# A change to a kernel

A Trainium2 kernel in raw Bass. Each change is traced through the code before it is run; then its result is given, and at the end why.

## The kernel

This version passes the check below. Parts that the changes do not touch are left out, as marked.

~~~python
import concourse.bass as bass
from concourse import mybir
from contextlib import ExitStack
F32 = mybir.dt.float32
I32 = mybir.dt.int32
BF16 = mybir.dt.bfloat16
ALU = mybir.AluOpType
ACT = mybir.ActivationFunctionType
AX = mybir.AxisListType.X
P = 128
B, S, D = 8, 256, 128
HALVES = S // P
ROW = S * D // P
# ... lines 14 to 26 left out
def row(b, n=ROW, at=0):
    return bass.ds(b * n + at, n if at == 0 else n)
def half(b, t):
    return bass.ds(b * ROW + t * D, D)
class Steps:
    def __init__(self, eng, sem, turn, per_turn):
        self.eng, self.sem, self.turn, self.per_turn, self.n = eng, sem, turn, per_turn, 0
# ... lines 34 to 39 left out
class Shared:
    def __init__(self, sem):
        self.sem, self.kept, self.turns = sem, {}, {}
    def take(self, stage, names, turns):
        if stage not in self.kept:
            self.kept[stage], self.turns[stage] = [self.sem(stage + "_" + n) for n in names], 0
        before = self.turns[stage]
        self.turns[stage] += turns
        return self.kept[stage], before
class Chip:
    pass
def allocate(nc, ctx):
    c = Chip()
    def sb(name, shape, dt=F32):
        return ctx.enter_context(nc.sbuf_tensor(name, shape, dt))
    c.X = sb("X", [P, B * ROW])
    c.Y = sb("Y", [P, B * ROW])
    c.ident = sb("ident", [P, P])
    c.identb = sb("identb", [P, P], BF16)
    c.causal = sb("causal", [P, P], BF16)
    c.bands = sb("bands", [P, 2 * P + WINDOW], BF16)
    c.shift = sb("shift", [P, P])
    c.carry = sb("carry", [P, P])
    c.headmask = sb("headmask", [P, P])
    c.headcol = sb("headcol", [P, NH])
    c.iota8 = sb("iota8", [P, HALVES, EXPERTS])
    c.neg_half = sb("neg_half", [P, 64])
    c.stats = sb("stats", [P, HALVES, 6])
    c.mv = sb("mv", [P, HALVES, 2])
    c.vareps = sb("vareps", [P, 32])
    c.rstd = sb("rstd", [P, 32])
    c.xn = sb("xn", [P, HALVES, D])
    c.xT = sb("xT", [P, S])
    c.next_row = sb("next_row", [P, HALVES, D])
    c.next_rowT = sb("next_rowT", [P, S])
# ... lines 75 to 81 stand in the diff
    c.probsT = sb("probsT", [P, 2, 512])
    c.recip = sb("recip", [P, 2, 32])
    c.ctx = sb("ctx", [P, HALVES, INNER])
    c.ctx2 = sb("ctx2", [P, HALVES, INNER])
    c.raw = sb("raw", [P, 4, 512])
    c.ctxT = sb("ctxT", [P, 8, S])
    c.wA = sb("wA", [P, 3 * INNER])
    c.wB = sb("wB", [P, 8 * D])
    c.wC = sb("wC", [P, 2 * FF])
    c.wD = sb("wD", [P, 3 * D])
    c.rope = sb("rope", [P, 4, HALVES, 2 * DH])
    c.ropes = sb("ropes", [P, 4, HALVES, DH])
    c.scl = sb("scl", [P, 4, DH])
    c.cols = sb("cols", [P, 32])
    c.colsA = sb("colsA", [P, 8 * DEPTH])
    c.rows = sb("rows", [P, 4, D])
    c.big = sb("big", [P, 2 * EXPERTS * 512])
    c.sq = sb("sq", [P, 2, 512])
    c.turnA = sb("turnA", [P, 2, 512])
    c.turnB = sb("turnB", [P, 2, 512])
    c.qk = sb("qk", [P, HALVES, 2, INNER])
    c.ss = sb("ss", [P, HALVES, 32])
    c.rs = sb("rs", [P, 3, HALVES, 32])
    c.v1 = sb("v1", [P, HALVES, D + 4])
    c.kvblock = sb("kvblock", [P, D + NH])
    c.hT = sb("hT", [P, 3, S])
    c.onehotT = sb("onehotT", [EXPERTS, S])
    c.bottom = sb("bottom", [EXPERTS, D])
    c.ints = sb("ints", [P, 64], I32)
    c.newton = sb("newton", [P, 3, 64])
    c.small = sb("small", [P, 16, HALVES * EXPERTS])
    c.bank = [ctx.enter_context(nc.psum_tensor(f"bank{i}", [P, 512], F32)) for i in range(8)]
    return c
def setup(nc, sem, c, io):
    loaded, zeroed, built = sem("x_loaded"), sem("consts_zeroed"), sem("consts_built")
    with nc.Block() as block:
        @block.sync
        def _(sp):
            for b in range(B):
                sp.dma_start(c.X[:, b * ROW:(b + 1) * ROW].rearrange("p (t d) -> p t d", t=HALVES),
                             io["x"][b].rearrange("(t p) d -> p t d", p=P)).then_inc(loaded, 16)
            sp.dma_start(c.headmask[:, :], io["headmask"]).then_inc(loaded, 16)
            sp.dma_start(c.headcol[:, :], io["headcol"]).then_inc(loaded, 16)
            sp.wait_ge(loaded, 16 * (B + 2))
        @block.vector
        def _(v):
            for tile, value in ((c.ident, 0.0), (c.identb, 0.0), (c.causal, 0.0), (c.bands, 0.0),
                                (c.shift, 0.0), (c.carry, 0.0), (c.neg_half, -0.5)):
                last = v.memset(tile[:, :], value)
            v.memset(c.V[:, :, :, :], 1.0)
            v.memset(c.xT[:, :], 0.0)
            v.memset(c.v1[:, :, :], 1.0)
            v.memset(c.hT[:, :, :], 1.0)
            last = v.memset(c.probsT[:, :, :], 0.0)
            last.then_inc(zeroed, 1)
        @block.gpsimd
        def _(pool):
            pool.wait_ge(zeroed, 1)
            def where(tile, n, keep, base, mult, step, fill):
                return pool.affine_select(out=tile, in_=tile, pattern=[[step, n]], compare_op=keep, fill=fill,
                                          base=base, channel_multiplier=mult)
            where(c.ident[:, :], P, ALU.not_equal, 0, 1, -1, 1.0)
            where(c.identb[:, :], P, ALU.not_equal, 0, 1, -1, 1.0)
            where(c.shift[:, :], P, ALU.not_equal, 1, 1, -1, 1.0)
            where(c.carry[:, :], P, ALU.not_equal, 1 - P, 1, -P, 1.0)
            where(c.causal[:, :], P, ALU.is_ge, 0, 1, -1, MASKED)
            first_half, second_half = c.bands[:, 0:P], c.bands[:, P:2 * P + WINDOW]
            where(first_half, P, ALU.is_ge, 0, 1, -1, MASKED)
            other = where(second_half, P + WINDOW, ALU.is_ge, WINDOW, 1, -1, MASKED)
            other.then_inc(built, 1)
            pool.wait_ge(built, 1)
            where(first_half, P, ALU.is_ge, WINDOW, -1, 1, MASKED)
            where(second_half, P + WINDOW, ALU.is_ge, 0, -1, 1, MASKED)
            pool.iota(c.small[:, 0, :].bitcast(I32), pattern=[[0, HALVES], [1, EXPERTS]], base=0,
                      channel_multiplier=0).then_inc(built, 1)
            pool.wait_ge(built, 2)
            pool.tensor_copy(c.iota8[:, :, :], c.small[:, 0, :].bitcast(I32).rearrange("p (t e) -> p t e", t=HALVES))
LN_STEPS = 2
class Norm:
    def __init__(self, c, src, gain=None, stage="norm", turns=B, bank=6):
        self.c, self.src, self.gain, self.bank = c, src, gain, c.bank[bank]
# ... lines 163 to 165 left out
    def source(self, b, t):
        if self.src is None:
            return self.c.xn[:, t, :]
        return self.src[:, half(b, t)]
    def vector(self, v, b, step, turn=None):
        c, turn = self.c, (b if turn is None else turn) + self.before
# ... lines 172 to 180 left out
        for t in range(HALVES):
            last = v.tensor_scalar(c.xn[:, t, :], self.source(b, t), c.mv[:, t, 0:1], c.rstd[:, t:t + 1],
                                   ALU.subtract, ALU.mult)
        last.then_inc(self.xn_ready, 1)
    def pool(self, g, turn):
        c, turn = self.c, turn + self.before
        g.wait_ge(self.var_ready, turn + 1)
        g.tensor_tensor(c.rstd[:, 0:HALVES], c.vareps[:, 0:HALVES], c.neg_half[:, 0:HALVES],
# ... lines 189 to 192 left out
    def transpose(self, pe, turn):
        c, turn = self.c, turn + self.before
        pe.wait_ge(self.xn_ready, turn + 1)
        for t in range(HALVES):
            last = pe.transpose(self.bank[:, t * P:(t + 1) * P], c.xn[:, t, :], c.ident[:, :])
# ... lines 198 to 201 left out
        c, turn = self.c, turn + self.before
# ... lines 203 to 208 left out
class Core:
# ... lines 210 to 218 left out
        self.at, n = [], 0
# ... lines 220 to 225 left out
    def scores(self, pe, turn, h):
        c = self.c
        out = c.bank[h % 2]
        at = 0
        for t in range(HALVES):
            q, k = self.operands(h)
            first = self.blocks[t][0]
            k0 = first[0] * P + first[1]
# ... lines 234 to 246 left out
        for i, (t, kt, k0, kn, at) in enumerate(self.at):
# ... lines 248 to 266 left out
        turn = turn + self.before
# ... lines 268 to 279 left out
        c, H, turn = self.c, self.heads, turn + self.before
# ... lines 281 to 304 left out
    def normalise(self, v, turn, group):
# ... lines 306 to 311 left out
        for t in range(HALVES):
            dst = c.ctx[:, t, group * n * (w - 1):(group + 1) * n * (w - 1)].rearrange("p (h w) -> p h w", h=n)
            last = v.tensor_tensor(dst, src[:, t, :, 0:w - 1],
                                   rec[:, t, :].unsqueeze(2).broadcast_to((P, n, w - 1)), ALU.mult)
        last.then_inc(self.ctx_ready, 1)
    def scalar(self, a, turn):
        c, H, turn = self.c, self.heads, turn + self.before
# ... lines 319 to 331 left out
class NarrowHeads:
# ... lines 333 to 340 left out
        self.at = (0, self.span[0])
# ... lines 342 to 378 left out
        c, turn = self.c, turn + self.before
# ... lines 380 to 394 left out
    def pick_q(self, v, turn, h):
        c = self.c
        v.tensor_scalar(c.qT[:, 1 + h % 4, :], c.qT[:, 0, :], c.headcol[:, h:h + 1], None,
                        ALU.mult).then_inc(self.q_alone, 1)
    def vector(self, v, turn):
        c, turn = self.c, turn + self.before
# ... lines 401 to 415 left out
        for t in range(HALVES):
            last = v.tensor_copy(c.ctx[:, t, 0:D].rearrange("p (h d) -> p h d", h=NH),
                                 rec[:, t, :].unsqueeze(2).broadcast_to((P, NH, HD)))
# ... lines 419 to 421 left out
        v.tensor_tensor(c.ctxT[:, 0, :], c.bank[4][:, 0:S], c.ctxT[:, 1, :], ALU.mult).then_inc(self.ctxT_ready, 1)
# ... lines 423 to 431 left out
        c, turn = self.c, turn + self.before
# ... lines 433 to 513 left out
def add_rows(v, step, x, b, more, bias=None):
    first = v.tensor_tensor(x[:, row(b)], x[:, row(b)], more, ALU.add)
    if bias is None:
        return first
    step.after(first)
    halves = x[:, row(b)].rearrange("p (t d) -> p t d", t=HALVES)
    return v.tensor_tensor(halves, halves, bias.unsqueeze(1).broadcast_to((P, HALVES, D)), ALU.add)
NEWTON_STEPS = 11
def rsqrt(v, step, c, x, y, part=None):
    n = x.shape[-1]
    ints, a, b, y2 = c.ints[:, 0:n], c.newton[:, 0, 0:n], c.newton[:, 1, 0:n], c.newton[:, 2, 0:n]
    if part != 1:
        step.after(v.tensor_scalar(ints, x.bitcast(I32), 1, None, ALU.logical_shift_right))
        step.after(v.tensor_scalar(a.bitcast(I32), ints, -1.0, MAGIC, ALU.mult, ALU.add))
    newton = ((a, b), (b, a), (a, y))
    for src, dst in newton if part is None else (newton[0:1], newton[1:])[part]:
        step.after(v.tensor_tensor(y2, src, src, ALU.mult))
        step.after(v.scalar_tensor_tensor(out=y2, in0=y2, scalar=-0.5, in1=x, op0=ALU.mult, op1=ALU.mult))
        step.after(v.scalar_tensor_tensor(out=dst, in0=y2, scalar=1.5, in1=src, op0=ALU.add, op1=ALU.mult))
def experts(nc, sem, c, name, io, x, gated):
# ... lines 534 to 551 left out
    def over(col):
        return col.unsqueeze(2).broadcast_to((P, HALVES, EXPERTS))
    with nc.Block() as block:
# ... lines 555 to 620 left out
        def _(a):
            a.wait_ge(loaded, all_loaded)
            a.activation(c.cols[:, 30:31], c.neg_half[:, 0:1], ACT.Silu if gated else ACT.Relu)
# ... lines 624 to 643 left out
        def _(v):
            v.wait_ge(loaded, all_loaded)
            def hottest(step, src, top_k, dst):
                step.after(v.tensor_reduce(top_k, src, AX, ALU.max))
                step.after(v.tensor_tensor(equal, src, over(top_k), ALU.is_equal))
                step.after(v.scalar_tensor_tensor(out=cand, in0=equal, scalar=-float(EXPERTS), in1=c.iota8[:, :, :],
                                                  op0=ALU.mult, op1=ALU.add))
                step.after(v.tensor_reduce(top[:, 5, :], cand, AX, ALU.min))
                step.after(v.tensor_tensor(dst, cand, over(top[:, 5, :]), ALU.is_equal))
            with v.Fori(0, B) as b:
# ... lines 654 to 657 left out
                if gated:
                    step.after(v.tensor_copy(logits, psum))
                    hottest(step, logits, top[:, 0, :], best1)
                    step.after(v.scalar_tensor_tensor(out=rest, in0=best1, scalar=MASKED, in1=logits, op0=ALU.mult,
# ... lines 662 to 665 left out
                    step.after(v.tensor_scalar(top[:, 4, :], top[:, 3, :], 0.5, 0.5, ALU.mult, ALU.add))
                    step.after(v.tensor_scalar(top[:, 5, :], top[:, 3, :], -0.5, 0.5, ALU.mult, ALU.add))
                    step.after(v.tensor_tensor(weight, best1, over(top[:, 4, :]), ALU.mult))
                    step.after(v.tensor_tensor(tmp, best2, over(top[:, 5, :]), ALU.mult))
                    step.after(v.tensor_tensor(weight, weight, tmp, ALU.add))
                    share = weight
                else:
                    step.after(v.tensor_tensor(logits, psum, c.rows[:, 0, 0:EXPERTS].unsqueeze(1)
                                               .broadcast_to((P, HALVES, EXPERTS)), ALU.add))
# ... lines 675 to 680 left out
                def gather(e):
                    v.wait_ge(down_in_psum, b * EXPERTS + e + 1)
                    src = c.bank[4 + e % 2]
                    for t in range(HALVES):
                        part, acc = src[:, t * D:(t + 1) * D], c.ctx[:, t, 0:D]
                        if e == 0:
                            last = v.tensor_scalar(acc, part, share[:, t, e:e + 1], None, ALU.mult)
                        else:
                            last = v.scalar_tensor_tensor(out=acc, in0=part, scalar=share[:, t, e:e + 1], in1=acc,
                                                          op0=ALU.mult, op1=ALU.add)
                    last.then_inc(acc_done, 1)
                    v.wait_ge(acc_done, b * EXPERTS + e + 1)
                for e in range(EXPERTS):
                    if gated:
# ... lines 695 to 697 left out
                        v.tensor_tensor(hidden[:, e % 2, :], c.sq[:, e % 2, :], c.bank[2 * (e % 2) + 1][:, :],
                                        ALU.mult).then_inc(hidden_ready, 1)
# ... lines 700 to 702 left out
                halves = x[:, row(b)].rearrange("p (t d) -> p t d", t=HALVES)
                step.after(v.tensor_tensor(halves, halves, c.ctx[:, :, 0:D], ALU.add))
                if not gated:
                    v.wait_ge(bias_in_psum, b + 1)
                    step.after(v.tensor_tensor(x[:, row(b)], x[:, row(b)], c.bank[7][:, S:2 * S], ALU.add))
# ... lines 708 to 710 left out
def linear_attention(nc, sem, c, name, io, x):
# ... lines 712 to 724 left out
    with nc.Block() as block:
# ... lines 726 to 764 left out
        def _(a):
            a.activation(c.cols[:, 30:31], c.neg_half[:, 0:1], ACT.Exp)
# ... lines 767 to 774 left out
        def _(v):
            v.wait_ge(loaded, 64)
            with v.Fori(0, B) as b:
# ... lines 778 to 793 left out
                v.tensor_tensor(c.kvblock[:, 0:D], c.bank[3][:, 0:D], c.headmask[:, :], ALU.mult)
                v.tensor_scalar(c.kvblock[:, D:D + NH], c.headcol[:, :], c.bank[3][:, D:D + 1], None,
                                ALU.mult).then_inc(kv_ready, 1)
# ... lines 797 to 801 left out
                for t in range(HALVES):
                    last = v.tensor_tensor(c.ctx[:, t, 0:D].rearrange("p (h d) -> p h d", h=NH),
                                           num[:, t, 0:D].rearrange("p (h d) -> p h d", h=NH),
                                           den[:, t, :].unsqueeze(2).broadcast_to((P, NH, HD)), ALU.mult)
# ... lines 806 to 809 left out
def rotary_attention(nc, sem, c, name, io, x):
# ... lines 811 to 818 left out
    with nc.Block() as block:
# ... lines 820 to 844 left out
        def _(a):
            a.activation(c.cols[:, 30:31], c.neg_half[:, 0:1], ACT.Exp)
# ... lines 847 to 857 left out
        def _(v):
            v.wait_ge(loaded, 32)
            with v.Fori(0, B) as b:
# ... lines 861 to 874 left out
                halves = x[:, row(b)].rearrange("p (t d) -> p t d", t=HALVES)
                v.tensor_tensor(halves, halves, c.ctx[:, :, 0:D], ALU.add)
                step.end()
def rotate(v, src, straight, crossed, n, width, cos, sin):
# ... lines 879 to 881 left out
    def each(t):
        return t.unsqueeze(1).broadcast_to((P, n, t.shape[-1]))
    v.tensor_tensor(straight, src, each(cos), ALU.mult)
    v.tensor_tensor(crossed[:, :, 0:h], src[:, :, h:width], each(sin[:, 0:h]), ALU.mult)
    return v.tensor_tensor(crossed[:, :, h:width], src[:, :, 0:h], each(sin[:, h:width]), ALU.mult)
def latent_attention(nc, sem, c, name, io, x):
# ... lines 888 to 898 left out
    with nc.Block() as block:
# ... lines 900 to 936 left out
        def _(a):
            a.activation(c.cols[:, 30:31], c.neg_half[:, 0:1], ACT.Exp)
# ... lines 939 to 949 left out
        def _(v):
# ... lines 951 to 953 left out
            v.tensor_tensor(tiles[:, 8, :], c.bank[0][:, 3 * D:4 * D], c.headmask[:, :],
                            ALU.mult).then_inc(value_ready, 1)
            v.tensor_tensor(blocks[:, 0:3 * D].rearrange("p (n d) -> p n d", n=3),
                            c.bank[0][:, 0:3 * D].rearrange("p (n d) -> p n d", n=3),
                            c.headmask[:, :].unsqueeze(1).broadcast_to((P, 3, D)), ALU.mult)
            v.wait_ge(value_in_psum, 1)
            v.tensor_tensor(blocks[:, 3 * D:4 * D], c.bank[1][:, 0:D], c.headmask[:, :],
                            ALU.mult).then_inc(blocks_ready, 1)
            with v.Fori(0, B) as b:
# ... lines 963 to 970 left out
                step.after(v.tensor_scalar(ss, ss, 1.0 / HD, RMS_EPS, ALU.mult, ALU.add))
                rsqrt(v, step, c, ss, c.rs[:, 0, :, :].rearrange("p t h -> p (t h)"))
                for t in range(HALVES):
                    last = v.tensor_tensor(c.turnA[:, t, 0:2 * D].rearrange("p (h d) -> p h d", d=HD),
                                           c.bank[t][:, 0:2 * D].rearrange("p (h d) -> p h d", d=HD),
                                           c.rs[:, 0, t, :].unsqueeze(2).broadcast_to((P, 2 * NH, HD)), ALU.mult)
                step.after(last)
                for t in range(HALVES):
                    for which in range(2):
                        src = c.turnA[:, t, which * D:(which + 1) * D].rearrange("p (h d) -> p h d", d=HD)
                        dst = qk[:, t, 0] if which == 0 else src
                        last = v.tensor_tensor(dst, src, c.rows[:, 0, which * HD:(which + 1) * HD].unsqueeze(1)
                                               .broadcast_to((P, NH, HD)), ALU.mult)
# ... lines 984 to 993 left out
                v.tensor_tensor(x[:, row(b)], x[:, row(b)], c.bank[7][:, 0:S], ALU.add)
                step.end()
def norm_rows(nc, c):
    (var_ready, rstd_ready, step_v), before = c.shared.take("rows", ("var_ready", "rstd_ready", "steps"), B)
    with nc.Block() as block:
        @block.gpsimd
        def _(g):
            with g.Fori(0, B) as b:
                g.wait_ge(var_ready, before + b + 1)
                g.tensor_tensor(c.rstd[:, 0:HALVES], c.vareps[:, 0:HALVES], c.neg_half[:, 0:HALVES],
                                ALU.pow).then_inc(rstd_ready, 1)
        @block.vector
        def _(v):
            with v.Fori(0, B) as b:
                step = Steps(v, step_v, before + b, LN_STEPS)
                for t in range(HALVES):
                    last = v.bn_stats(c.stats[:, t, :], c.X[:, half(b, t)])
                step.after(last)
                v.memset(c.vareps[:, 30:31], 0.0)
                for t in range(HALVES):
                    last = v.bn_aggr(c.mv[:, t, :], c.stats[:, t, :])
                step.after(last)
                v.tensor_scalar(c.vareps[:, 0:HALVES], c.mv[:, :, 1], LN_EPS, None, ALU.add).then_inc(var_ready, 1)
                v.wait_ge(rstd_ready, before + b + 1)
                for t in range(HALVES):
                    v.tensor_scalar(c.Y[:, half(b, t)], c.X[:, half(b, t)], c.mv[:, t, 0:1], c.rstd[:, t:t + 1],
                                    ALU.subtract, ALU.mult)
                step.end()
def add_back(nc, c):
    with nc.Block() as block:
        @block.vector
        def _(v):
            v.tensor_tensor(c.X[:, :], c.X[:, :], c.Y[:, :], ALU.add)
QK_CHUNKS = 4
CHUNKS = 3 * INNER // 512
ROTATED = HALVES * QK_CHUNKS
CHUNK_ORDER = [(0, 0), (0, 4), (0, 1), (0, 2), (0, 5), (0, 3), (1, 0), (1, 4), (1, 1), (1, 2), (1, 5), (1, 3)]
QK_ORDER = [x for x in CHUNK_ORDER if x[1] < QK_CHUNKS]
PE_XT_SLOT, PE_CHUNK_SLOT = 0, 1
PE_CHUNK_SLOTS = {1 + j // 2: [j - j % 2, j - j % 2 + 1] for j in range(HALVES * CHUNKS)}
ACT_CHUNK_SLOTS = {1 + k: v for k, v in PE_CHUNK_SLOTS.items()}
DVE_ROTATE_SLOTS = {3: (0,), 4: (1, 2), 5: (3,), 6: (4,), 7: (5, 6), 8: (7,)}
DVE_RSQRT_SLOT = 9
PE_CTXT_SLOTS = {8: (0, 1), 9: (2, 3)}
COPY_CTXT_SLOTS = {9: (0, 1), 10: (2, 3)}
COPY_LAST_SLOT = 10
# ... lines 1040 to 1046 stand in the diff
SPAN = (P, P + WINDOW)
AT = (0, P)
FIRST_KEY = (0, P - WINDOW)
GROUPS_OF_2 = NH // 2
def windowed_transformers(nc, sem, c, name, io):
    w = io[name]
    names = ("attn_weights", "ff_weights", "tables_loaded", "tables_ready", "attn_added", "ff_added", "steps",
             "row_copied", "rowT_in_psum", "xT_ready", "chunk_in_psum", "chunk_copied", "chunk_squared",
             "straight_ready", "chunk_rotated", "sum_ready", "rs_ready", "first_half_scaled", "second_half_scaled", "qkT_in_psum",
             "qT_copied", "kT_copied", "scores_ready", "negmax_ready", "probs_ready", "probsT_in_psum",
             "probsT_ready", "ctx_in_psum", "recip_ready", "ctx_ready", "ctxT_in_psum", "ctxT_by_scalar",
             "ctxT_by_vector", "out_in_psum", "shifted_in_psum", "shifted_ready", "kept_ready", "ff_in_psum",
             "gelu_ready", "hidden_ready", "ff_out_in_psum", "ff_steps")
    s = Chip()
    (s.attn_weights, s.ff_weights, tables_loaded, s.tables_ready, s.attn_added, s.ff_added, s.steps,
     s.row_copied, s.rowT_in_psum, s.xT_ready, s.chunk_in_psum, s.chunk_copied, s.chunk_squared,
     s.straight_ready, s.chunk_rotated, s.sum_ready, s.rs_ready, s.first_half_scaled, s.second_half_scaled, s.qkT_in_psum,
     s.qT_copied, s.kT_copied, s.scores_ready, s.negmax_ready, s.probs_ready, s.probsT_in_psum,
     s.probsT_ready, s.ctx_in_psum, s.recip_ready, s.ctx_ready, s.ctxT_in_psum, s.ctxT_by_scalar,
     s.ctxT_by_vector, s.out_in_psum, s.shifted_in_psum, s.shifted_ready, s.kept_ready, s.ff_in_psum,
     s.gelu_ready, s.hidden_ready, s.ff_out_in_psum, ff_steps) = [sem(name + "_" + n) for n in names]
    ff_norm = Norm(c, None, (c.cols[:, 0:1], c.cols[:, 1:2]), "window_norm", 0, 4)
    wqkv, wo = c.wA[:, :], c.wB[:, :]
    w1, w2 = c.wC[:, :], c.wD[:, :]
    n_attn, n_ff = 16 * 3, 16 * 3
    vn, tn = HALVES * NH * (DH + 1), 8 * S
    V = (c.V, c.big[:, 0:vn].rearrange("p (t h e) -> p t h e", t=HALVES, h=NH))
    qT = (c.qT, c.big[:, vn:vn + tn].rearrange("p (k s) -> p k s", k=8))
    kT = (c.kT, c.big[:, vn + tn:vn + 2 * tn].rearrange("p (k s) -> p k s", k=8))
    ctx = (c.ctx, c.ctx2)
    at = vn + 2 * tn
    hT = (c.hT, c.big[:, at:at + 3 * S].rearrange("p (k s) -> p k s", k=3))
# ... lines 1079 to 1081 left out
    def scale(eng, t, w0, w1):
        n = (w1 - w0) * NH
        both = c.qk[:, t, w0:w1, :].rearrange("p w (h d) -> p (w h) d", d=DH)
        return eng.tensor_tensor(both, both, c.rs[:, 0, t, w0 * NH:w1 * NH].unsqueeze(2).broadcast_to((P, n, DH)),
                                 ALU.mult)
# ... lines 1087 to 1103 left out
        for (tq, tk, k0, kn, at, to) in blocks:
            last = pe.transpose(c.bank[2 + h % 2][0:kn, to:to + P], c.probs[:, h % 2, at:at + kn], c.ident[:, :])
        last.then_inc(s.probsT_in_psum, 1)
    def pe_weigh(pe, turn, j, h, first):
        group, w = h // 2, DH + 1
        pe.wait_ge(s.probsT_ready, turn * NH + h + 1)
        if h % 2 == 0 and not (first and group < 2):
            pe.wait_ge(s.ctx_ready, turn * GROUPS_OF_2 + group - 1)
        if h == 2 and first:
# ... lines 1113 to 1122 left out
    def pe_prepare(pe, q, slot, alone=False, start=False):
        if slot == PE_XT_SLOT:
            pe.wait_ge(s.row_copied, q + 1)
# ... lines 1126 to 1130 left out
            for t in range(HALVES):
                last = pe.transpose(c.bank[6][:, t * P:(t + 1) * P], c.next_row[:, t, :], c.ident[:, :])
            last.then_inc(s.rowT_in_psum, 1)
        for i in PE_CHUNK_SLOTS.get(slot, ()):
# ... lines 1135 to 1141 left out
        for i in PE_QKT_SLOTS.get(slot, ()):
# ... lines 1143 to 1157 left out
    def pe_finish(pe, turn, j, slot, alone=False):
        for i in PE_CTXT_SLOTS.get(slot, ()):
# ... lines 1160 to 1170 left out
            last.then_inc(s.ctxT_in_psum, 1)
        if slot == PE_OUT_SLOT:
            pe.wait_ge(s.ctxT_by_scalar, (turn + 1) * 2)
            pe.wait_ge(s.ctxT_by_vector, (turn + 1) * 2)
            for t in range(HALVES):
                for k in range(8):
                    last = pe.matmul(c.bank[7][:, t * D:(t + 1) * D], c.ctxT[:, k, t * P:(t + 1) * P],
                                     wo[:, k * D:(k + 1) * D], start=(k == 0), stop=(k == 7))
            last.then_inc(s.out_in_psum, 1)
    def pe_window(pe, turn, j, first=False, last=False):
        for h in range(NH):
            pe_turn_probs(pe, turn, h)
            if h + 2 < NH:
                pe_scores(pe, turn, j, h + 2)
            elif not last:
                pe_scores(pe, turn + 1, 1 - j, h + 2 - NH)
            if h >= 1:
                pe_weigh(pe, turn, j, h - 1, first)
            elif not first:
                pe_weigh(pe, turn - 1, 1 - j, NH - 1, False)
            if not first:
                pe_finish(pe, turn - 1, 1 - j, h, last)
            if not last:
                pe_prepare(pe, turn + 1, h, False, first)
        if last:
            pe_weigh(pe, turn, j, NH - 1, False)
            pe_shift(pe, turn - (B - 1), 0)
            for slot in range(NH):
                pe_finish(pe, turn, j, slot, True)
            ff_norm.transpose(pe, turn - (B - 1))
# ... lines 1201 to 1208 stand in the diff
                g.wait_ge(s.chunk_copied, q * len(CHUNK_ORDER) + CHUNK_ORDER.index((t, k)) + 1)
                if m >= 2:
                    g.wait_ge(s.sum_ready, q * ROTATED + m - 1)
                cos = c.ropes[:, 2 * (k // 2), t, :].unsqueeze(1).broadcast_to((P, 8, DH))
                g.tensor_tensor(c.turnA[:, m % 2, :].rearrange("p (h d) -> p h d", h=8),
                                c.raw[:, m % 4, :].rearrange("p (h d) -> p h d", h=8), cos,
                                ALU.mult).then_inc(s.straight_ready, 1)
            if m >= 1:
                t, k = QK_ORDER[m - 1]
                g.wait_ge(s.straight_ready, q * ROTATED + m)
                g.wait_ge(s.chunk_rotated, q * ROTATED + m)
                g.tensor_tensor(c.qk[:, t, k // 2, (k % 2) * 512:(k % 2) * 512 + 512], c.turnA[:, (m - 1) % 2, :],
                                c.turnB[:, (m - 1) % 2, :], ALU.add).then_inc(s.sum_ready, 1)
        if slot == POOL_SCALE_SLOT:
            g.wait_ge(s.rs_ready, q + 1)
            g.wait_ge(s.sum_ready, (q + 1) * ROTATED)
            scale(g, 0, 0, 2).then_inc(s.first_half_scaled, 1)
    def act_probs(a, turn, h):
        a.wait_ge(s.negmax_ready, turn * NH + h + 1)
        for t in range(HALVES):
            last = a.activation(c.probs[:, h % 2, AT[t]:AT[t] + SPAN[t]], c.bank[h % 2][:, AT[t]:AT[t] + SPAN[t]],
                                ACT.Exp, bias=c.negmax[:, h, t:t + 1])
        last.then_inc(s.probs_ready, 1)
    def act_copy_probs(a, turn, h):
        a.wait_ge(s.probsT_in_psum, turn * NH + h + 1)
        k0, kn, to = blocks[2][2:4] + blocks[2][5:6]
        a.activation(c.probsT[:, h % 2, 0:2 * P], c.bank[2 + h % 2][:, 0:2 * P], ACT.Identity)
        a.activation(c.probsT[k0:k0 + kn, h % 2, to:to + P], c.bank[2 + h % 2][0:kn, to:to + P],
                     ACT.Identity).then_inc(s.probsT_ready, 1)
    def act_copy_chunks(a, q, j, slot):
        for i in ACT_CHUNK_SLOTS.get(slot, ()):
# ... lines 1240 to 1252 left out
    def act_prepare(a, q, j, slot):
        hi = D // 2
        if slot == PE_XT_SLOT:
            a.wait_ge(s.rowT_in_psum, q + 1)
            a.activation(c.next_rowT[0:hi, :], c.bank[6][0:hi, 0:S], ACT.Identity)
            a.activation(c.next_rowT[hi:D, 0:1], c.bank[6][hi:D, 0:1], ACT.Copy, scale=0.0)
            a.activation(c.next_rowT[hi:D, 1:S], c.bank[6][hi:D, 0:S - 1], ACT.Identity).then_inc(s.xT_ready, 1)
        for i in COPY_QKT_SLOTS.get(slot, ()):
# ... lines 1261 to 1263 left out
    def act_finish(a, turn, slot):
        for i in COPY_CTXT_SLOTS.get(slot, ()):
# ... lines 1266 to 1268 left out
    def act_window(a, turn, j, first=False, last=False):
        for h in range(NH):
# ... lines 1271 to 1277 left out
            if not first:
# ... lines 1279 to 1292 left out
    def dve_normalise(v, turn, j, group):
# ... lines 1294 to 1300 left out
        v.tensor_tensor(dst, src[:, :, 0:DH].rearrange("p (t h) d -> p t h d", t=HALVES),
                        rec.rearrange("p (t h) -> p t h", t=HALVES).unsqueeze(3).broadcast_to((P, HALVES, 2, DH)),
                        ALU.mult).then_inc(s.ctx_ready, 1)
    def dve_prepare(v, step, q, j, slot):
        ss, rs = c.ss[:, :, :].rearrange("p t h -> p (t h)"), c.rs[:, 0, :, :].rearrange("p t h -> p (t h)")
        for m in DVE_ROTATE_SLOTS.get(slot, ()):
# ... lines 1307 to 1315 left out
            for to, frm in ((0, h2), (h2, 0)):
                last = v.tensor_tensor(out[:, :, to:to + h2], src[:, :, frm:frm + h2],
                                       sin[:, to:to + h2].unsqueeze(1).broadcast_to((P, 8, h2)), ALU.mult)
# ... lines 1319 to 1330 left out
        for i in COPY_QKT_SLOTS.get(slot, ()):
# ... lines 1332 to 1334 left out
    def dve_finish(v, turn, b, slot):
        for i in COPY_CTXT_SLOTS.get(slot, ()):
            if i % 2 == 1:
                v.wait_ge(s.ctxT_in_psum, turn * 4 + i + 1)
                v.tensor_copy(part_of(c.ctxT, i), c.bank[6][:, :]).then_inc(s.ctxT_by_vector, 1)
        if slot == DVE_OUT_SLOT:
            v.wait_ge(s.out_in_psum, turn + 1)
            v.tensor_tensor(c.Y[:, row(b)], c.Y[:, row(b)], c.bank[7][:, 0:S], ALU.add).then_inc(s.attn_added, 1)
    def dve_steps(v, q):
        return Steps(v, s.steps, q, 1 + NEWTON_STEPS)
    def dve_window(v, turn, b, j, first=False, last=False):
        step = None if last else dve_steps(v, turn + 1)
        for h in range(NH):
            if h + 1 < NH:
                dve_negmax(v, turn, h + 1)
            elif not last:
                dve_negmax(v, turn + 1, 0)
            if h % 2 == 1 and h >= 3:
                dve_normalise(v, turn, j, (h - 3) // 2)
            elif h == 1 and not first:
                dve_normalise(v, turn - 1, 1 - j, GROUPS_OF_2 - 1)
            if not first:
                dve_finish(v, turn - 1, b - 1, h)
            if not last:
                dve_prepare(v, step, turn + 1, 1 - j, h)
        if last:
            dve_normalise(v, turn, j, GROUPS_OF_2 - 1)
            for slot in range(NH):
                dve_finish(v, turn, b, slot)
                if slot == COPY_LAST_SLOT:
# ... lines 1365 to 1370 stand in the diff
        for t in range(HALVES):
            last = pe.matmul(c.bank[3][:, t * hi:(t + 1) * hi], c.shift[:, :],
                             c.Y[:, bass.ds(b * ROW + t * D + hi, hi)], start=True, stop=(t == 0))
            if t == 1:
                last = pe.matmul(c.bank[3][:, t * hi:(t + 1) * hi], c.carry[:, :],
                                 c.Y[:, bass.ds(b * ROW + hi, hi)], start=False, stop=True)
        last.then_inc(s.shifted_in_psum, 1)
    def pe_ff_out(pe, turn, j):
        pe.wait_ge(s.hidden_ready, (turn + 1) * 3)
        pe.wait_ge(s.ff_added, FF_FROM + turn)
        for t in range(HALVES):
            for k, (at, n) in enumerate(FF_CHUNKS):
                m = n + (k == 2)
# ... lines 1384 to 1390 stand in the diff
        for k, (at, n) in enumerate(FF_CHUNKS):
            if not first:
                pe.wait_ge(s.hidden_ready, turn * 3 + k - 2)
            for side in range(2):
# ... lines 1395 to 1417 stand in the diff
            a.wait_ge(s.ff_in_psum, turn * 3 + k + 1)
# ... lines 1419 to 1426 stand in the diff
        v.wait_ge(s.kept_ready, turn + 1)
        ff_norm.vector(v, b, step, turn)
        step.end()
# ... lines 1430 to 1436 stand in the diff
            v.wait_ge(s.gelu_ready, turn * 3 + k + 1)
            v.scalar_tensor_tensor(out=hT[j][0:n, k, :], in0=c.bank[k][0:n, 0:S],
# ... lines 1439 to 1446 stand in the diff
            @block.sync
            def _(sp):
                sp.dma_start(c.rope[:, :, :, 0:DH], w["rope"]).then_inc(tables_loaded, 16)
                with sp.Fori(layer0, layer1) as d:
                    sp.wait_ge(s.attn_added, ATTN_FROM + d * B - 1)
                    sp.dma_start(wqkv, w["wqkv"][bass.ds(d, 1)].rearrange("a p n -> (a p) n")).then_inc(s.attn_weights, 16)
                    sp.dma_start(c.scl[:, :, :].rearrange("p a b -> p (a b)"),
                                 w["scales"][bass.ds(d, 1)].rearrange("a n -> (a n)").partition_broadcast(P)).then_inc(s.attn_weights, 16)
                    sp.wait_ge(s.attn_added, ATTN_FROM + d * B)
                    sp.dma_start(wo, w["wo"][bass.ds(d, 1)].rearrange("a p n -> (a p) n")).then_inc(s.attn_weights, 16)
                    sp.wait_ge(s.ff_added, FF_FROM + d * B)
                    sp.dma_start(w1, w["w1"][bass.ds(d, 1)].rearrange("a p n -> (a p) n")).then_inc(s.ff_weights, 16)
                    sp.dma_start(w2, w["w2"][bass.ds(d, 1)].rearrange("a p n -> (a p) n")).then_inc(s.ff_weights, 16)
                    sp.dma_start(c.cols[:, 0:8], w["cols"][bass.ds(d, 1)].rearrange("a p n -> (a p) n")).then_inc(s.ff_weights, 16)
                sp.wait_ge(s.attn_weights, n_attn * layer1)
                sp.wait_ge(s.ff_weights, n_ff * layer1)
            @block.tensor
            def _(pe):
                def layer(d, last):
                    turn = d * B
                    pe_scores(pe, turn, 0, 0)
                    pe_scores(pe, turn, 0, 1)
                    pe_window(pe, turn, 0, first=True)
                    with pe.Fori(0, B // 2 - 1) as pair:
                        pe_window(pe, turn + pair * 2 + 1, 1)
                        pe_window(pe, turn + pair * 2 + 2, 0)
# ... lines 1473 to 1481 stand in the diff
                        if slot == PE_CHUNK_SLOT:
                            pe.wait_ge(s.attn_weights, weights)
                        pe_prepare(pe, turn, slot, True, True)
                prepare(layer0 * B, range(NH), (layer0 + 1) * n_attn)
                with pe.Fori(layer0, layer1 - 1) as d:
                    layer(d, False)
                layer(layer1 - 1, True)
            @block.gpsimd
            def _(g):
                def prepare(d, slots):
                    for slot in slots:
                        if slot == PE_XT_SLOT:
                            g.wait_ge(s.tables_ready, d + 1)
                        pool_prepare(g, d * B, 0, slot)
                def layer(d, last):
                    with g.Fori(1, B) as b:
                        for slot in range(NH):
                            pool_prepare(g, d * B + b, b, slot)
                    pool_ff(g, d * B, 0)
# ... lines 1501 to 1508 stand in the diff
                layer(layer1 - 1, True)
            @block.scalar
            def _(a):
                def prepare(turn, slots):
                    for slot in slots:
                        act_copy_chunks(a, turn, 0, slot)
                        act_prepare(a, turn, 0, slot)
                def layer(d, last):
                    turn = d * B
                    a.activation(c.cols[:, 30:31], c.neg_half[:, 0:1], ACT.Exp)
                    act_probs(a, turn, 0)
                    act_window(a, turn, 0, first=True)
                    with a.Fori(0, B // 2 - 1) as pair:
                        act_window(a, turn + pair * 2 + 1, 1)
                        act_window(a, turn + pair * 2 + 2, 0)
                    a.wait_ge(s.ff_weights, d * n_ff + n_ff)
# ... lines 1525 to 1533 stand in the diff
                layer(layer1 - 1, True)
            @block.vector
            def _(v):
                if number == 0:
                    v.sem_inc(s.attn_added, ATTN_FROM)
                    v.sem_inc(s.ff_added, FF_FROM)
                v.wait_ge(tables_loaded, 16 * (number + 1))
                v.memset(c.recip[:, 0, 31:32], 0.0)
                v.memset(V[1][:, :, :, :], 1.0)
                v.memset(hT[1][:, :, :], 1.0)
                def tables(d):
                    v.wait_ge(s.attn_weights, (d + 1) * n_attn)
                    v.tensor_tensor(c.ropes[:, :, :, :], c.rope[:, :, :, 0:DH],
                                    c.scl[:, :, :].unsqueeze(2).broadcast_to((P, 4, HALVES, DH)),
                                    ALU.mult).then_inc(s.tables_ready, 1)
                    v.wait_ge(s.tables_ready, d + 1)
                def prepare(d, step, slots):
                    for slot in slots:
                        if slot == PE_XT_SLOT:
                            tables(d)
                        dve_prepare(v, step, d * B, 0, slot)
                def layer(d, last):
                    turn = d * B
                    dve_negmax(v, turn, 0)
                    dve_window(v, turn, 0, 0, first=True)
                    with v.Fori(0, B // 2 - 1) as pair:
                        dve_window(v, turn + pair * 2 + 1, pair * 2 + 1, 1)
                        dve_window(v, turn + pair * 2 + 2, pair * 2 + 2, 0)
                    dve_window(v, turn + B - 1, B - 1, 1, last=True)
# ... lines 1563 to 1571 stand in the diff
                step = dve_steps(v, layer0 * B)
                prepare(layer0, step, range(NH))
                step.end()
                with v.Fori(layer0, layer1 - 1) as d:
                    layer(d, False)
                layer(layer1 - 1, True)
    return run
def store(nc, sem, c, io):
    stored = sem("stored")
    with nc.Block() as block:
        @block.sync
        def _(sp):
            for b in range(B):
                sp.dma_start(io["out"][b].rearrange("(t p) d -> p t d", p=P),
                             c.X[:, b * ROW:(b + 1) * ROW].rearrange("p (t d) -> p t d", t=HALVES)).then_inc(stored, 16)
            sp.wait_ge(stored, 16 * B)
STOP = 99
def program(nc, io):
    with ExitStack() as ctx:
        c = allocate(nc, ctx)
        def sem(name):
            return ctx.enter_context(nc.semaphore(name))
        c.shared = Shared(sem)
        setup(nc, sem, c, io)
        transformer = windowed_transformers(nc, sem, c, "wt", io)
        def layer_on_Y(body):
            norm_rows(nc, c)
            body()
            add_back(nc, c)
        def last_block():
            plain_attention(nc, sem, c, "a3", io, c.Y, False, True)
            experts(nc, sem, c, "e3", io, c.Y, False)
# ... lines 1604 to 1613 left out
        for part in parts[:STOP]:
            part()
# ... lines 1616 to 1667 left out
        for k, (at, n) in enumerate(FF_CHUNKS):
# ... lines 1669 to 1714 left out
~~~

## The check

Each version is built for the chip and then run in the instruction-level simulator with its race detector on. The run must end, and the outputs must be finite and agree with the reference within bounds. A version can fail by a data race, a semaphore race, a deadlock, NaN or inf, wrong values, a read of memory that it has not written, or a refusal by the build. The simulator fills memory that was never written with NaN and refuses most reads of bytes that still belong to an earlier tile.

## Change 1, to the kernel above

~~~diff
--- before.py
+++ after.py
@@ -75,7 +75,6 @@
     c.qT = sb("qT", [P, 8, S])
     c.kT = sb("kT", [P, 8, S])
     c.V = sb("V", [P, HALVES, NH, DH + 1])
-    c.spare = sb("spare", [P, 1])
     c.sums = sb("sums", [P, HALVES, NH])
     c.negmax = sb("negmax", [P, NH, HALVES])
     c.probs = sb("probs", [P, 2, 512])
@@ -1040,7 +1039,7 @@
 PE_OUT_SLOT, DVE_OUT_SLOT = 11, 12
 PE_QKT_SLOTS = {12: (0, 1), 13: (2, 3), 14: (4, 5), 15: (6, 7)}
 COPY_QKT_SLOTS = {12: (0,), 13: (1, 2), 14: (3, 4), 15: (5, 6, 7)}
-PREPARE_IN_FF = {2: (0, 1, 2), 3: (3, 4, 5), 4: (6, 7, 8), 5: (9, 10, 11), 6: (12, 13), 7: (14, 15)}
+PREPARE_IN_FF = {2: ((0,), (1,)), 3: ((2,), (3,)), 4: ((4,), (5,)), 5: ((6,), (7, 8)), 6: ((9, 10), (11,)), 7: ((12, 13), (14, 15))}
 POOL_ROTATE_SLOTS = {2: (0,), 3: (1, 2), 4: (3,), 5: (4,), 6: (5, 6), 7: (7,), 8: (8,)}
 POOL_SCALE_SLOT = 10
 ATTN_FROM, FF_FROM = 2, B
@@ -1201,8 +1200,8 @@
     def pool_prepare(g, q, b, slot):
         if slot == PE_XT_SLOT:
             g.wait_ge(s.ff_added, FF_FROM + q - B + 1)
-            g.memset(c.spare[:, 0:1], 0.0)
-            g.tensor_copy(c.next_row[:, :, :].rearrange("p t d -> p (t d)"), c.Y[:, row(b)]).then_inc(s.row_copied, 1)
+            g.tensor_tensor(c.next_row[:, :, :].rearrange("p t d -> p (t d)"), c.Y[:, row(b)], c.Y[:, row(b)],
+                            ALU.max).then_inc(s.row_copied, 1)
         for m in POOL_ROTATE_SLOTS.get(slot, ()):
             if m < ROTATED:
                 t, k = QK_ORDER[m]
@@ -1365,6 +1364,8 @@
                     dve_ff_norm(v, turn - (B - 1), 0)
         else:
             step.end()
+    def beside_ff(step, part):
+        return PREPARE_IN_FF[step][part] if step in PREPARE_IN_FF else ()
     def pe_shift(pe, turn, b):
         pe.wait_ge(s.attn_added, ATTN_FROM + turn + 1)
         hi = D // 2
@@ -1384,7 +1385,7 @@
                 last = pe.matmul(c.bank[5][:, t * D:(t + 1) * D], hT[j][0:m, k, t * P:(t + 1) * P],
                                  w2[0:m, k * D:(k + 1) * D], start=(k == 0), stop=(k == 2))
         last.then_inc(s.ff_out_in_psum, 1)
-    def pe_ff_step(pe, turn, b, j, first=False, last=False):
+    def pe_ff_step(pe, turn, b, j, first, last, beside):
         if not last:
             pe_shift(pe, turn + 1, b + 1)
         ff_norm.wait_transposed(pe, turn)
@@ -1395,23 +1396,24 @@
                 done = pe.matmul(c.bank[k][0:n, side * S:(side + 1) * S],
                                  w1[:, side * FF + at:side * FF + at + n], c.xT[:, :], start=True, stop=True)
             done.then_inc(s.ff_in_psum, 1)
+        beside(b, 0)
         if not first:
             pe_ff_out(pe, turn - 1, 1 - j)
         if not last:
             ff_norm.transpose(pe, turn + 1)
+        beside(b, 1)
     def pool_ff(g, turn, b):
         g.wait_ge(s.shifted_in_psum, turn + 1)
-        g.memset(c.spare[:, 0:1], 0.0)
         hi = D // 2
-        g.tensor_copy(c.xn[:, :, 0:hi],
-                      c.Y[:, row(b)].rearrange("p (t d) -> p t d", t=HALVES)[:, :, 0:hi]).then_inc(s.kept_ready, 1)
+        kept = c.Y[:, row(b)].rearrange("p (t d) -> p t d", t=HALVES)[:, :, 0:hi]
+        g.tensor_tensor(c.xn[:, :, 0:hi], kept, kept, ALU.max).then_inc(s.kept_ready, 1)
         ff_norm.pool(g, turn)
     def act_shifted(a, turn):
         hi = D // 2
         a.wait_ge(s.shifted_in_psum, turn + 1)
         a.activation(c.xn[:, :, hi:D], c.bank[3][:, 0:D].rearrange("p (t d) -> p t d", t=HALVES),
                      ACT.Identity).then_inc(s.shifted_ready, 1)
-    def act_ff_step(a, turn, last=False):
+    def act_ff_step(a, turn, b, last, beside):
         if not last:
             act_shifted(a, turn + 1)
         for k, (at, n) in enumerate(FF_CHUNKS):
@@ -1419,8 +1421,10 @@
             a.activation(c.probs[0:n, :, :].rearrange("p a b -> p (a b)")[:, k * S:(k + 1) * S],
                          c.bank[k][0:n, S:2 * S], ACT.Gelu,
                          bias=c.cols[0:n, 5 + k:6 + k]).then_inc(s.gelu_ready, 1)
+        beside(b, 0)
         if not last:
             ff_norm.scalar(a, turn + 1)
+        beside(b, 1)
     def dve_ff_norm(v, turn, b):
         step = Steps(v, ff_steps, turn, LN_STEPS)
         v.wait_ge(s.shifted_ready, turn + 1)
@@ -1430,7 +1434,7 @@
     def dve_ff_add(v, turn, b):
         v.wait_ge(s.ff_out_in_psum, turn + 1)
         v.tensor_tensor(c.Y[:, row(b)], c.Y[:, row(b)], c.bank[5][:, 0:S], ALU.add).then_inc(s.ff_added, 1)
-    def dve_ff_step(v, turn, b, j, first=False, last=False):
+    def dve_ff_step(v, turn, b, j, first, last, beside):
         if not last:
             dve_ff_norm(v, turn + 1, b + 1)
         for k, (at, n) in enumerate(FF_CHUNKS):
@@ -1439,8 +1443,10 @@
                                    scalar=c.cols[0:n, 2 + k:3 + k],
                                    in1=c.probs[0:n, :, :].rearrange("p a b -> p (a b)")[:, k * S:(k + 1) * S],
                                    op0=ALU.add, op1=ALU.mult).then_inc(s.hidden_ready, 1)
+        beside(b, 0)
         if not first:
             dve_ff_add(v, turn - 1, b - 1)
+        beside(b, 1)
     def run(number):
         layer0, layer1 = number * DEPTH, (number + 1) * DEPTH
         with nc.Block() as block:
@@ -1473,9 +1479,8 @@
                     pe_window(pe, turn + B - 1, 1, last=True)
                     pe.wait_ge(s.ff_weights, d * n_ff + n_ff)
                     for b in range(B):
-                        pe_ff_step(pe, turn + b, b, b % 2, first=(b == 0), last=(b == B - 1))
-                        if not last:
-                            prepare(turn + B, PREPARE_IN_FF.get(b, ()), (d + 2) * n_attn)
+                        pe_ff_step(pe, turn + b, b, b % 2, b == 0, b == B - 1, lambda step, part: last or prepare(
+                            turn + B, beside_ff(step, part), (d + 2) * n_attn))
                     pe_ff_out(pe, turn + B - 1, 1)
                 def prepare(turn, slots, weights):
                     for slot in slots:
@@ -1501,8 +1506,8 @@
                     for b in range(B):
                         if b + 1 < B:
                             pool_ff(g, d * B + b + 1, b + 1)
-                        if not last:
-                            prepare(d + 1, PREPARE_IN_FF.get(b, ()))
+                        for part in range(0 if last else 2):
+                            prepare(d + 1, beside_ff(b, part))
                 prepare(layer0, range(NH))
                 with g.Fori(layer0, layer1 - 1) as d:
                     layer(d, False)
@@ -1525,9 +1530,8 @@
                     act_window(a, turn + B - 1, 1, last=True)
                     a.activation(c.cols[:, 30:31], c.neg_half[:, 0:1], ACT.Gelu)
                     for b in range(B):
-                        act_ff_step(a, turn + b, last=(b == B - 1))
-                        if not last:
-                            prepare(turn + B, PREPARE_IN_FF.get(b, ()))
+                        act_ff_step(a, turn + b, b, b == B - 1, lambda step, part: last or prepare(
+                            turn + B, beside_ff(step, part)))
                 prepare(layer0 * B, range(NH))
                 with a.Fori(layer0, layer1 - 1) as d:
                     layer(d, False)
@@ -1563,9 +1567,8 @@
                     v.wait_ge(s.ff_weights, d * n_ff + n_ff)
                     step = None if last else dve_steps(v, turn + B)
                     for b in range(B):
-                        dve_ff_step(v, turn + b, b, b % 2, first=(b == 0), last=(b == B - 1))
-                        if not last:
-                            prepare(d + 1, step, PREPARE_IN_FF.get(b, ()))
+                        dve_ff_step(v, turn + b, b, b % 2, b == 0, b == B - 1, lambda at, part: last or prepare(
+                            d + 1, step, beside_ff(at, part)))
                     dve_ff_add(v, turn + B - 1, B - 1)
                     if not last:
                         step.end()
~~~

### Trace

1. The diff, hunk by hunk.
 - Allocation: `c.spare` ([P, 1] SBUF) is removed.
 - `PREPARE_IN_FF`: each FF step 2..7 now holds two tuples of slots, and the slots move to other steps.
 - `pool_prepare`, slot 0: the memset of `c.spare` goes, and the copy of `c.Y` into `c.next_row` becomes `tensor_tensor(..., ALU.max)` of a row with itself. `row_copied` is kept.
 - `beside_ff(step, part)` is new.
 - `pe_ff_step`: `beside(b, 0)` follows the ff_in matmuls (banks 0..2), and `beside(b, 1)` follows `ff_norm.transpose`.
 - `pool_ff`: the memset goes, and the copy into `c.xn[:, :, 0:hi]` becomes a max. `kept_ready` is kept.
 - `act_ff_step`: part 0 follows the Gelu loop, part 1 follows `ff_norm.scalar`. It gains `b`.
 - `dve_ff_step`: part 0 follows the hidden products, part 1 follows `dve_ff_add`.
 - The PE, ACT and DVE callers pass a lambda. The pool caller loops `for part in range(0 if last else 2)`.

2. Is the table complete? Its slots are 0 | 1, 2 | 3, 4 | 5, 6 | 7 8, 9 10 | 11, 12 13 | 14 15. Each of 0..15 occurs once and in order. Steps 0 and 1 are absent, so `beside_ff` returns `()`. The trailing commas make single entries tuples, so `for slot in slots` iterates correctly.

3. Do the lambdas bind rightly? Each is called inside the step function during its own loop trip. `last or prepare(...)` skips the call in the last layer, where `last` is the argument of `layer`. On DVE the lambda names its argument `at`, so `step` still means `dve_steps(v, turn + B)`. This holds.

4. Are the new pool operations legal and exact? `c.Y`, `c.next_row` and `c.xn` are SBUF fp32, and max(x, x) is x. No PSUM operand is given to GpSimd. The two inputs are the same view, with matching shapes [P, 256] and [P, 2, 64]. `c.spare` is used in no printed line after the edit. The memset wrote only `c.spare`, incremented nothing and had no wait attached. Each pool core reads its own partitions of `c.Y`, which DVE wrote and `ff_added` or `shifted_in_psum` covers.

5. Slot 0 in step 2, part 0, layer d, q = (d+1)*8. Pool waits `ff_added >= FF_FROM + q - B + 1` = 8 + 8d + 1. DVE adds row 0 in step 1, through `dve_ff_add(v, turn - 1, b - 1)`. DVE's `tables` waits for the weights of d+1. Their load waits `attn_added >= ATTN_FROM + (d+1)*8` at most, and the attention of layer d is complete by then. Slot 0 can proceed.

6. Chunks between PE and ACT. PE computes chunks 0,1 in slot 1 and 2,3 in slot 2; ACT copies them in slots 2 and 3. The bank waits inside `pe_prepare` are left out. Where PE part 1 depends on ACT part 1, ACT's preceding `ff_norm.scalar` depends on a transpose that PE issues before its own part 1. No cycle shows there in the printed order.

7. Now pool against DVE, since both sit in the rotation. The lines are:
 - `POOL_ROTATE_SLOTS = {2: (0,), 3: (1, 2), 4: (3,), 5: (4,), 6: (5, 6), 7: (7,), 8: (8,)}`
 - `DVE_ROTATE_SLOTS = {3: (0,), 4: (1, 2), 5: (3,), 6: (4,), 7: (5, 6), 8: (7,)}`
 - in the pool, for m >= 1: `g.wait_ge(s.chunk_rotated, q * ROTATED + m)`.
 Pool slot 2, m=0: no rotated wait. Slot 3, m=1: needs `chunk_rotated` 8q+1, given by DVE m=0 in its slot 3. Slot 3, m=2: needs 8q+2, which is DVE m=1, and DVE does m=1 in slot 4. So pool slot 3 cannot finish until DVE is inside slot 4. The incrementing line of `chunk_rotated` is left out, but the counts q*ROTATED+m with m up to 8 match one increment per rotated chunk.

8. Where do slots 3 and 4 sit? Before the change both were in step 3, `3: (3, 4, 5)`, so pool in slot 3 met DVE in slot 4 of the same step. Now slot 3 is step 3, part 1, and slot 4 is step 4, part 0. Can DVE reach step 4, part 0 while pool stands in step 3, part 1?

9. DVE step 4 begins, before any `beside`, with `dve_ff_norm(v, turn + 1, b + 1)`, the norm of row 5. It executes `v.wait_ge(s.kept_ready, turn + 1)`, where turn is 8d+5, so it needs 8d+6. Pool increments `kept_ready` once per `pool_ff`: row 0 before its loop, then row b+1 at the head of trip b. The trips give:
 - b=0: row 1, value 8d+2
 - b=3: row 4, value 8d+5
 - b=4: row 5, value 8d+6.
 Pool's queue is trip 3 `pool_ff(4)`, slot 2, slot 3, and only then trip 4 `pool_ff(5)`.

10. The circle: pool, in slot 3 with m=2, waits for `chunk_rotated` 8q+2. DVE has done m=0 in step 3, part 1, and then waits for `kept_ready` 8d+6 at the head of step 4. Pool would give that only after slot 3. Each engine's stream runs in program order, and a blocked wait holds everything behind it. Neither PE nor ACT increments `kept_ready` or `chunk_rotated` in the printed lines. Timing cannot open it.

11. Is the non-last path reached? `with g.Fori(layer0, layer1 - 1) as d: layer(d, False)` runs DEPTH-1 trips. The value of DEPTH is left out; with any DEPTH above 1 this loop makes at least one trip. So the first layer should already meet it.

12. The similar pair further on: pool slot 6 does m=6 and needs `chunk_rotated` 8q+6, DVE m=5 in slot 7. Slot 6 is step 5, part 0, and slot 7 is step 5, part 1. DVE passes only `dve_ff_add(row 4)` between them, which needs PE's `pe_ff_out`, and no `pool_ff` lies between. That crossing stays inside one step and would close. Pool slots 4, 5, 7 and 8 need DVE m=2, 3, 6 and 7, each done by DVE in the same or an earlier slot.

13. Weighing: the max operations, the missing memsets and the lambdas close. Splitting slots 3 and 4 across an FF step boundary leaves pool and DVE waiting on each other in the first non-last layer, on every schedule. The forecast is a hang before any output is stored. The residual doubt is in the left-out rotate lines of DVE and the value of DEPTH.

Verdict before the run: it deadlocks (chance of passing: 4 in 100).

### Result

The version was refused by the build.

~~~text
AssertionError: tensor_tensor on nc.gpsimd: max with in0 dt.float32, in1 dt.float32 and out dt.float32 has no Pool-engine datapath: with a floating-point out the Pool engine runs only pow, or add, subtract and mult on floating-point inputs (neuron-cc: NCC_IBIR766 "the Pool engine only supports pow/add/subtract/mult for float TensorTensor", or NCC_IXCG966 / NCC_IXCG083 when in0 is a 32- or 64-bit integer); use nc.vector.tensor_tensor
  line 1494, in run: @block.gpsimd
  line 1511, in _: prepare(layer0, range(NH))
  line 1500, in prepare: pool_prepare(g, d * B, 0, slot)
  line 1203, in pool_prepare: g.tensor_tensor(c.next_row[:, :, :].rearrange("p t d -> p (t d)"), c.Y[:, row(b)], c.Y[:, row(b)],
~~~

## Trying a fix

The message refuses ALU.max on nc.gpsimd with float32 inputs and output: Pool runs pow, or add, subtract and mult there. Its line 1203 is the c.next_row copy that the change turned into a max; pool_ff has the same slip on c.xn. Both need a legal exact copy. tensor_copy supplies it without the removed memset, as setup already does, and leaves the work on Pool. A second fault is hidden: steps 9 and 10 of the trace hold. Pool in slot 3, m=2, waits for chunk_rotated 8q+2 from DVE slot 4, but DVE waits first for kept_ready 8d+6, which Pool gives in trip 4. One cure is that slots 3 and 4 share an FF step. Moving slot 4 into step 3, part 1, supplies this and keeps the split table.

~~~diff
--- before.py
+++ after.py
@@ -1040,5 +1040,5 @@
 PE_QKT_SLOTS = {12: (0, 1), 13: (2, 3), 14: (4, 5), 15: (6, 7)}
 COPY_QKT_SLOTS = {12: (0,), 13: (1, 2), 14: (3, 4), 15: (5, 6, 7)}
-PREPARE_IN_FF = {2: ((0,), (1,)), 3: ((2,), (3,)), 4: ((4,), (5,)), 5: ((6,), (7, 8)), 6: ((9, 10), (11,)), 7: ((12, 13), (14, 15))}
+PREPARE_IN_FF = {2: ((0,), (1,)), 3: ((2,), (3, 4)), 4: ((), (5,)), 5: ((6,), (7, 8)), 6: ((9, 10), (11,)), 7: ((12, 13), (14, 15))}
 POOL_ROTATE_SLOTS = {2: (0,), 3: (1, 2), 4: (3,), 5: (4,), 6: (5, 6), 7: (7,), 8: (8,)}
 POOL_SCALE_SLOT = 10
@@ -1201,6 +1201,5 @@
         if slot == PE_XT_SLOT:
             g.wait_ge(s.ff_added, FF_FROM + q - B + 1)
-            g.tensor_tensor(c.next_row[:, :, :].rearrange("p t d -> p (t d)"), c.Y[:, row(b)], c.Y[:, row(b)],
-                            ALU.max).then_inc(s.row_copied, 1)
+            g.tensor_copy(c.next_row[:, :, :].rearrange("p t d -> p (t d)"), c.Y[:, row(b)]).then_inc(s.row_copied, 1)
         for m in POOL_ROTATE_SLOTS.get(slot, ()):
             if m < ROTATED:
@@ -1407,5 +1406,5 @@
         hi = D // 2
         kept = c.Y[:, row(b)].rearrange("p (t d) -> p t d", t=HALVES)[:, :, 0:hi]
-        g.tensor_tensor(c.xn[:, :, 0:hi], kept, kept, ALU.max).then_inc(s.kept_ready, 1)
+        g.tensor_copy(c.xn[:, :, 0:hi], kept).then_inc(s.kept_ready, 1)
         ff_norm.pool(g, turn)
     def act_shifted(a, turn):
~~~

Both Pool copies return to an operation that the passing version built, with their increments kept. Slots 3 and 4 now meet inside step 3, where DVE needs no further kept_ready. The pair of slots 6 and 7 stays inside step 5, and slots 0 to 15 keep their order. The remaining risk is a bank, ring or squaring wait in the left-out lines that crosses a part boundary, or an ordering that the removed memsets gave; neither shows in the printed lines. Chance of passing: 83 in 100.

The patched version passed the check.

The run confirms that the patched version builds and ends in the simulator with right values; it was not run on a chip. The patch cures the refusal. It gives up the max form of both copies, keeps the memsets out, and leaves step 4, part 0, empty. No run met the wait cycle, so the table edit is not proven on its own; that DVE gives `chunk_rotated` 8q+2 in slot 4 rests on a left-out increment.

## Why change 1 failed

The rule, from the message, is one for `tensor_tensor` and goes by engine, ALU operation and the dtypes of output and inputs together. The original `g.tensor_copy` calls named no binary operation, which kept both places clear of it. For the wait cycle the rule is that when Pool waits in a slot for an increment from DVE, DVE must not first have to wait for an increment that Pool gives only after that slot. The original table did this with `3: (3, 4, 5)`.

On a chip. The build refuses this version, so no program exists and nothing reaches a chip.

The trace in hindsight. Step 4 went wrong. It asked whether the new operations are legal and answered from memory space, dtype and shapes: "`c.Y`, `c.next_row` and `c.xn` are SBUF fp32, and max(x, x) is x." The ALU operation itself was never tested against the engine. Step 13 repeats the error when it counts the max operations among what closes. The printed Pool `tensor_tensor` calls elsewhere use only `ALU.pow`, `ALU.mult` and `ALU.add`, so `ALU.max` was a new pair of engine and operation that needed its own check.

Steps 7 to 10 hold on the printed waits, with the DVE increment inferred from the counts as step 7 says. The cycle itself was not run: the refusal comes earlier, and the patched version no longer has slots 3 and 4 in different FF steps. Ranking the deadlock as the first failure was the consequence of step 4.

To carry over. When a change replaces a Pool copy with `tensor_tensor`, check the ALU operation together with the output and input dtypes against what the Pool engine accepts, before tracing any waits. For float output the message allows only pow, or add, subtract and mult on float inputs.
